# A change to a kernel

A Trainium2 kernel in raw Bass. Each change is traced through the code before it is run; then its result is given, and at the end why.

## The reference

~~~python
import numpy as np
import jax
import jax.numpy as jnp
def _softmax(x, axis=-1):
    return jax.nn.softmax(x, axis=axis)
def _gelu(x):
    return jax.nn.gelu(x, approximate=True)
def _silu(x):
    return jax.nn.silu(x)
def _sigmoid(x):
    return jax.nn.sigmoid(x)
def _layernorm(x, axis=-1, eps=1e-5):
    m = jnp.mean(x, axis=axis, keepdims=True)
    v = jnp.var(x, axis=axis, keepdims=True)
    return (x - m) / jnp.sqrt(v + eps)
def _scatter_add(tgt, idx, src, axis=0):
    return tgt.at[idx].add(src)
def _segment_sum(src, seg, n):
    return jax.ops.segment_sum(src, seg, n)
kernel_name = 'mk_adj_preln_d1_adj_256_915fe2'
def setup_inputs(seed: int = 0):
    np.random.seed(seed)
    _w = jnp.asarray
    def _rec_inputs():
        import jax
        import jax.numpy as jnp
        _gk = jax.random.key(seed)
        x = -0.0005207 + 1.001 * jax.random.normal(jax.random.fold_in(_gk, 1), (8192, 256), jnp.float32)
        _w = (1.0 + jnp.arange(8192, dtype=jnp.float32)) ** -0.5
        _w = _w / _w.mean()
        _pij = jnp.clip(0.00195312 * _w[:, None] * _w[None, :], 0.0, 1.0)
        _a = jax.random.uniform(jax.random.fold_in(_gk, 2), (8192, 8192)) < _pij
        adj = _a.astype(jnp.int32)
        return x, adj
    x, adj = _rec_inputs()
    def _L0_gnn_setup():
        import jax, jax.numpy as jnp
        import numpy as np
        N, D = (8192, 256)
        NEG_BIG = -9000000000000000.0
        key = jax.random.key(seed)
        k1, k2, k3 = jax.random.split(key, 3)
        h = jax.random.normal(k1, (N, D), dtype=jnp.float32)
        adj = jax.random.randint(k2, (N, N), 0, 2, dtype=jnp.int32)
        bound = np.sqrt(6.0 / (2 * D + 1)).astype(np.float32)
        a = jax.random.uniform(k3, (2 * D, 1), dtype=jnp.float32, minval=-bound, maxval=bound)
        return {'h': h, 'adj': adj, 'a': a}
    _L0_gnn_all = _L0_gnn_setup()
    _L0_gnn_in = {k: v for k, v in _L0_gnn_all.items() if k in ('a', )}
    del _L0_gnn_all
    return {
        "x": x,
        "adj": adj,
        "L0_gnn_a": _L0_gnn_in["a"],
    }
def reference(x, adj, L0_gnn_a):
    import jax
    import jax.numpy as jnp
    def _L0_gnn_ref(h, adj, a):
        import jax, jax.numpy as jnp
        import numpy as np
        N, D = (8192, 256)
        NEG_BIG = -9000000000000000.0
        d = h.shape[1]
        h1 = h @ a[:d]
        h2 = h @ a[d:]
        e = jax.nn.leaky_relu(h1 + h2.T, negative_slope=0.01)
        attention = jnp.where(adj > 0, e, NEG_BIG)
        attention = jax.nn.softmax(attention, axis=1)
        return attention @ h
    h = jnp.maximum(_layernorm(x, axis=-1), 0.0)
    x = x + _L0_gnn_ref(h, adj, L0_gnn_a)
    return x
_drawn_inputs = setup_inputs
def setup_inputs(seed=0):
    import zlib
    import numpy as np
    out = dict(_drawn_inputs(seed))
    spreads = {}
    factors = {}
    for name, (base, spread) in spreads.items():
        noise = np.random.default_rng([zlib.crc32(name.encode()), seed]).standard_normal(out[name].shape)
        drawn = base * np.exp(spread * noise) if base else spread * noise
        out[name] = jnp.asarray(drawn.astype(out[name].dtype))
    for name, factor in factors.items():
        out[name] = (out[name] * factor).astype(out[name].dtype)
    return out
~~~

## The kernel

This version passes the check below. Parts that the changes do not touch are left out, as marked.

~~~python
import concourse.bass as bass
from concourse import mybir
from contextlib import ExitStack
from collections import namedtuple
Visit = namedtuple("Visit", "v n0 b c0 its prev pb f pa make phase made nxt head tail dt dt_next deep rest wide pwide")
def masked_graph_attention(nc, x, adj, a, out):
    f32, f32r, i32, i8 = mybir.dt.float32, mybir.dt.float32r, mybir.dt.int32, mybir.dt.int8
    f8 = mybir.dt.float8e5
    ALU = mybir.AluOpType
    ACT = mybir.ActivationFunctionType
    ds = bass.ds
    P = 128
    N, D = x.shape
    G = 4
    BLK = P * G
    NB = N // BLK
    NT = N // P
    CI, PI = 2, 4
    NTOT = NB * NB // CI
    PAIR = 2 * BLK
    WC = D + 2
    HW = WC + 2
    HL, LL = 4, 2
    TAIL = 5
    TINY = 1e-37
    EPS = 1e-5
    SLOPE = 0.01
    HEADROOM = 35.0
    Q = NB // 4
    SH = NB // 2
    NPART = 3 * SH
    NFIN = 2 * SH
    WIDE = NB // CI
    MID, LATE = 0, 4
    N_MID = 2 * 22
    x_w = x.rearrange("(c p e) d -> c p e d", p=P, e=G)
    x_t = x.rearrange("(b t p) d -> b p t d", p=P, t=G)
    out_t = out.rearrange("(b t p) d -> b p t d", p=P, t=G)
    adj_turned = adj.rearrange("(b g r) j -> b r g j", r=32, g=4 * G)
    adj_v = adj.rearrange("(b t p) j -> b p t j", p=P, t=G)
    a_row = a.rearrange("k o -> o k")
    part = nc.dram_tensor("part_sums", (SH, P, G, WC), f32, kind="Internal").ap()
    r_dram = nc.dram_tensor("r_rows", (NB, BLK), f32, kind="Internal").ap()
    r_cols = r_dram.rearrange("c (p e) -> c p e", e=G)
    ctx = ExitStack()
    with ctx:
        def sb(name, shape, dt):
            return ctx.enter_context(nc.sbuf_tensor(name, shape, dt))
        def pb(name, shape, dt):
            return ctx.enter_context(nc.psum_tensor(name, shape, dt))
        def sem(name):
            return ctx.enter_context(nc.semaphore(name))
        h_hi = sb("h_hi", [P, NT, HW], f32r)
        h_lo = sb("h_lo", [P, NT, D], f32r)
        adj_in = sb("adj_in", [P, CI, G, BLK], i32)
        mask8 = sb("mask8", [P, CI, G, BLK], f8)
        x_last = adj_in[:, 0, 0:2, :].rearrange("p u j -> p (u j)").bitcast(f32).rearrange("p (e d) -> p e d", e=G)
        mask_words = mask8[:, :, :, :].rearrange("p c t j -> p (c t j)").bitcast(f32).rearrange(
            "p (c t w) -> p c t w", c=CI, t=G)
        work = sb("work", [P, 8 * BLK + G * WC], f32)
        halves = work[:, 0:10 * BLK].rearrange("p (n j) -> p n j", j=BLK)
        W = halves[:, 2:6, :].rearrange("p (k u) j -> p k (u j)", u=2)
        xo = work[:, 8 * BLK:].rearrange("p (t w) -> p t w", w=WC)
        wide_w = [halves[:, 2:4, :], halves[:, 4:6, :], halves[:, 2:9:6, :], halves[:, 4:10:5, :]]
        deep_w = [halves[:, 2:4, :], halves[:, 4:6, :], halves[:, 6:8, :], halves[:, 1:6:4, :]]
# ... lines 66 to 100 left out
        T = pb("T", [P, CI, BLK], f32)
# ... lines 102 to 108 left out
        s_adj = [sem(f"adj_loaded{i}") for i in range(CI)]
# ... lines 110 to 120 left out
        s_mask = sem("mask_ready")
# ... lines 122 to 126 left out
        s_T = sem("mask_transposed")
        s_turn = [sem(f"adj_turned_loaded{i}") for i in range(CI)]
        s_TV = sem("mask_transposed_by_vector")
# ... lines 130 to 162 left out
        def run(eng, steps, h_made=None, h_summed=None):
            def visit(V):
                if V.its == 2:
                    steps(V, V.n0, V.c0, True, False, False)
                    steps(V, V.n0 + 1, V.c0 + CI, False, True, True)
                else:
                    steps(V, V.n0, V.c0, True, False, False)
                    steps(V, V.n0 + 1, V.c0 + CI, False, True, False)
                    steps(V, V.n0 + 2, V.c0 + 2 * CI, False, False, False, True)
                    with eng.Fori(3, V.its - 1) as it:
                        steps(V, V.n0 + it, V.c0 + it * CI, False, False, False)
                    steps(V, V.n0 + V.its - 1, V.c0 + (V.its - 1) * CI, False, False, True)
            def quarter(v, q, prev, make=None, phase=None, made=None, nxt=None, head=False, turn=False,
                        dt=MID, dt_next=MID, deep=False, wide=False, pwide=False):
                visit(Visit(v=v, n0=2 * v, b=v - SH * q, c0=Q * q, its=Q // CI, prev=prev,
                            pb=SH - 1 if turn else v - 1 - SH * q, f=None,
                            pa=v - SH - 1, make=make, phase=phase, made=made,
                            nxt=v + 1 - SH * q if nxt is None else nxt,
                            head=head, tail=False, dt=dt, dt_next=dt_next, deep=deep, rest=None, wide=wide, pwide=pwide))
            def finals(m, prev):
                n0 = 2 * NPART + (2 + WIDE) * m
                visit(Visit(v=NPART + 2 * m, n0=n0, b=m, c0=NB - Q, its=Q // CI, prev=prev, pb=m + SH - 1, f=2 * m - 1,
                            pa=2 * SH - 1, make=None, phase=None, made=None, nxt=m + SH,
                            head=False, tail=False, dt=LATE, dt_next=LATE, deep=True, rest=m, wide=False, pwide=False))
                tail = isinstance(m, int) and m == SH - 1
                visit(Visit(v=NPART + 2 * m + 1, n0=n0 + 2, b=m + SH, c0=0, its=WIDE, prev="rest", pb=m, f=2 * m,
                            pa=2 * SH + m, make=None, phase=None, made=None, nxt=None if tail else m + 1,
                            head=False, tail=tail, dt=LATE, dt_next=LATE, deep=True, rest=None, wide=False, pwide=False))
            def two(j, q1, q2, prev1, prev2, nxt=None, dt=MID, wide=(False, False, False)):
                quarter(5 + 2 * j, q1, prev1, make=SH + j, phase="early", made=SH - 1 + j, nxt=nxt, dt=dt,
                        wide=wide[1], pwide=wide[0])
                quarter(6 + 2 * j, q2, prev2, make=SH + j, phase="late", turn=q2 != q1, wide=wide[2], pwide=wide[1])
            quarter(0, 0, None, head=True, dt=0, dt_next=0)
            quarter(1, 0, "first", make=Q, phase="whole", dt=0, dt_next=0, wide=True)
            with eng.Fori(2, 5) as v:
                quarter(v, 0, "first", make=v + 3, phase="whole", made=v + 2, dt=0, dt_next=0, wide=True, pwide=True)
            two(0, 0, 0, "first", "first", dt=0, wide=(True, True, True))
            two(1, 0, 1, "first", "first", nxt=0, wide=(True, True, False))
            with eng.Fori(2, 5) as j:
                two(j, 1, 1, "added", "added")
            two(5, 1, 2, "added", "added", nxt=0)
            with eng.Fori(6, 8) as j:
                two(j, 2, 2, "added", "added")
            quarter(21, 2, "added", made=NB - 1, dt_next=LATE)
            if h_made is not None:
                h_made()
            quarter(22, 2, "added", dt=LATE, dt_next=LATE, deep=True)
            quarter(23, 2, "added", nxt=0, dt=LATE, dt_next=LATE, deep=True)
            if h_summed is not None:
                h_summed()
            finals(0, "added")
            with eng.Fori(1, SH - 1) as m:
                finals(m, "full")
            finals(SH - 1, "full")
        @block.sync
        def _(sp):
            def load_x(c, parity, wait):
                if wait:
                    sp.wait_ge(s_z, G * (c - 1))
                sp.dma_start(x_bufs[parity], x_w[c]).then_inc(s_x[parity], 16)
            def load_more_x(c):
                sp.wait_ge(s_z, G * c)
                if isinstance(c, int) and c == Q:
                    sp.wait_ge(s_dot, 2 * G * Q + 2)
                sp.sem_inc(s_lgate, 1)
                sp.dma_start(x_bufs[0], x_w[c]).then_inc(s_x[0], 16)
            def load_adj(b, c, n, kc, wait, dt):
                if wait:
                    sp.wait_ge(s_mask, n * CI + kc - 1)
                    sp.sem_inc(s_lgate, 1)
                for q in range(4 if dt else 0):
                    sp.dma_start(adj_in[32 * q:32 * q + 32, kc, G - dt:G, :],
                                 adj_turned[b, :, 4 * (G - dt):4 * G, ds(c * BLK + q * P, P)]).then_inc(s_turn[kc], 16)
                if dt < G:
                    sp.dma_start(adj_in[:, kc, 0:G - dt, :], adj_v[b, :, 0:G - dt, ds(c * BLK, BLK)]
                                 ).then_inc(s_adj[kc], 16)
            def load_r(V):
                if V.head:
                    sp.wait_ge(s_aps, 1)
                    sp.wait_ge(s_dot, 2 * G * (Q - 1) + 2)
                    sp.wait_ge(s_rd, 16 * 2)
                else:
                    sp.wait_ge(s_rd, 16 * (V.nxt + 1))
                    sp.sem_inc(s_lgate, 1)
                    sp.wait_ge(s_w, PI * V.n0)
                    sp.sem_inc(s_lgate, 1)
                    sp.wait_ge(s_rr, 16 * V.v)
                sp.sem_inc(s_lgate, 1)
                sp.dma_start(r_rep[:, (V.v + 1) % 2, :], r_dram[ds(V.nxt, 1), :].partition_broadcast(P)).then_inc(
                    s_rr, 16)
            def steps(V, n, c, first, second, last, third=False):
                if V.head and first:
                    load_x(0, 0, False)
                    sp.dma_start(r_rep[:, 1, :], a_row.partition_broadcast(P)).then_inc(s_a, 16)
                for kc in range(CI):
                    if V.head and not first:
                        load_x(c + kc, kc, True)
                    if V.head and first and kc == 1:
                        load_x(1, 1, False)
                        sp.dma_start(x_ahead, x_w[2]).then_inc(s_xa, 16)
                    load_adj(V.b, c + kc, n, kc, not (V.head and first), V.dt)
                    if V.phase in ("early", "whole") and first and kc == 0:
                        load_more_x(V.make)
                    if V.nxt is not None and last and kc == (1 if V.head else 0):
                        load_r(V)
            run(sp, steps)
            sp.wait_ge(s_mask, NTOT * CI - 1)
            sp.dma_start(x_last, x_t[NB - 1]).then_inc(s_xlast, 16)
            for t in range(G):
                sp.wait_ge(s_tail, TAIL * (t + 1))
                sp.dma_start(out_t[NB - 1][:, t, :], x_last[:, t, :]).then_inc(s_out, 16)
            sp.wait_ge(s_out, 16 * (NFIN - 1 + G))
        @block.gpsimd
        def _(pool):
# ... lines 277 to 287 left out
            def norm(c, parity):
                pool.wait_ge(s_st, c + 1)
                if not isinstance(c, int) or c > 1:
                    pool.wait_ge(s_z, G * (c - 1) if isinstance(c, int) and c < Q else G * c)
                nc.gpsimd.tensor_tensor(rstd[:, parity, :], mv[:, parity, :, 1], eps[:], ALU.add).then_inc(s_pool, 1)
                if not isinstance(c, int) or c > 0:
                    pool.wait_ge(s_rs, c)
                nc.gpsimd.tensor_tensor(nmean[:], zeros[:], mv[:, parity, :, 0], ALU.subtract)
# ... lines 296 to 338 left out
            def sum_rows(c):
                for e in range(G):
                    pool.wait_ge(s_hs, G * (c - Q) + e + 1)
                    nc.gpsimd.tensor_tensor(hsum[:], hsum[:], hb[:, e, :], ALU.add).then_inc(s_hs, 1)
# ... lines 343 to 353 left out
            def add_prior(V):
                pool.wait_ge(s_prior, 16 * (V.pa + 1))
                pool.wait_ge(s_free, G * V.v)
                for t in range(G):
                    last = nc.gpsimd.tensor_tensor(stage[:, t, :], stage[:, t, :], prior[:, t, :], ALU.add)
                last.then_inc(s_add, 1)
# ... lines 360 to 372 left out
            def steps(V, n, c, first, second, last, third=False):
                if V.head and first:
                    norm(0, 0)
                    shift_of_exps()
                    norm(1, 1)
                    scale_h(0, 0)
                    early_rest_h(0)
                    norm(2, 0)
                    scale_h(1, 1)
                    early_rest_h(1)
                    norm(3, 1)
                if V.head and not first:
                    for m in (2, 3):
                        scale_h(m, m % CI)
                        early_rest_h(m)
                if V.made is not None and first:
                    scale_h(V.made, 0)
                    sum_rows(V.made)
                if V.prev in ("added", "rest") and first:
                    add_prior(V)
                if V.phase in ("early", "whole") and first:
                    norm(V.make, 0)
                if V.made is not None and first:
                    rest_h(V.made, 0)
                if V.prev == "full" and second or V.prev == "rest" and third:
                    for t in range(G):
                        finish(V.f, t)
            run(pool, steps)
        @block.scalar
        def _(act):
            def h_rows(c, parity, tiles):
                h = h_bufs[parity]
                xs = x_bufs[parity]
                if 0 in tiles:
                    act.wait_ge(s_rs, c + 1)
                    if isinstance(c, int) and c < Q:
                        if c == 2:
                            act.wait_ge(s_x[0], 32)
                        if c > 1:
                            act.wait_ge(s_hl, c - 1)
                            act.wait_ge(s_hsum, c - 1)
                    else:
                        act.wait_ge(s_hq, c)
                        act.wait_ge(s_hh, c)
                        if isinstance(c, int) and c == Q:
                            act.wait_ge(s_hsum, Q)
                        else:
                            act.wait_ge(s_hs, G * (c - Q) + 1)
                for e in tiles:
                    nc.scalar.activation(h[:, e, :], xs[:, e, :], ACT.Relu, bias=shift[:, parity, e:e + 1],
                                         scale=rstd[:, parity, e:e + 1]).then_inc(s_z, 1)
            def exps(c, parity):
                k = ds(G * c, G)
                act.wait_ge(s_dot, 2 * G * (c + 1) + 2)
                if isinstance(c, int) and c < Q:
                    if c == 0:
                        act.wait_ge(s_ns, 1)
                    if c > 1:
                        act.wait_ge(s_hl, c - 1)
                else:
                    act.wait_ge(s_hl, c)
                first_r = nc.scalar.activation(r_all[:, k], h12[:, parity, 0, :], ACT.Exp, bias=nn[:], scale=1.0 - SLOPE)
                if isinstance(c, int) and c == 0:
                    first_r.then_inc(s_er, 1)
                nc.scalar.activation(g_all[:, k], h12[:, parity, 1, :], ACT.Exp, bias=nn[:], scale=SLOPE - 1.0)
                nc.scalar.activation(q4[:, parity, :], h12[:, parity, 1, :], ACT.Exp, bias=nn[:]).then_inc(s_ex, 1)
            def store_r(c):
                act.wait_ge(s_ex, c + 1)
                if not isinstance(c, int) or c > 0:
                    act.wait_ge(s_rd, 16 * c)
                act.dma_start(r_cols[c], r_all[:, ds(G * c, G)]).then_inc(s_rd, 16)
            def round_h(c, parity, tiles):
                h = h_bufs[parity]
                if 0 in tiles:
                    act.wait_ge(s_z, G * (c + 1))
                    act.wait_ge(s_ex, c + 1)
                for e in tiles:
                    nc.scalar.activation(h_hi[:, ds(G * c + e, 1), 0:D], h[:, e:e + 1, :], ACT.Copy,
                                         scale=q4[:, parity, e:e + 1])
                if G - 1 in tiles:
                    nc.scalar.activation(h_hi[:, ds(G * c, G), D:D + 1],
                                         q4[:, parity, :].rearrange("p (e o) -> p e o", o=1), ACT.Copy).then_inc(s_hh, 1)
            def early_round_h(m, tiles):
                parity = m % CI
                if 0 in tiles:
                    act.wait_ge(s_z, G * (m + 1))
                    act.wait_ge(s_ex, m + 1)
                    nc.scalar.activation(h_hi[:, G * m:G * (m + 1), D:D + 1],
                                         q4[:, parity, :].rearrange("p (e o) -> p e o", o=1), ACT.Copy).then_inc(s_h0, 1)
                for e in tiles:
                    nc.scalar.activation(h_hi[:, G * m + e:G * m + e + 1, 0:D], h_bufs[parity][:, e:e + 1, :], ACT.Copy,
                                         scale=q4[:, parity, e:e + 1]).then_inc(s_hh if e == G - 1 else s_h0, 1)
            def convert(n, kc, wait, dt):
                if dt < G:
                    act.wait_ge(s_adj[kc], 16 * (n + 1))
                if dt:
                    act.wait_ge(s_turn[kc], 64 * (n - N_MID + 1))
                if dt == G and not (isinstance(n, int) and n == N_MID):
                    act.wait_ge(s_TV, (n - N_MID) * CI + kc - 1)
                elif wait:
                    act.wait_ge(s_T, n * CI + kc - 1)
                act.sem_inc(s_gate, 1)
                nc.scalar.activation(mask8[:, kc, :, :].rearrange("p t j -> p (t j)"),
                                     adj_in[:, kc, :, :].rearrange("p t j -> p (t j)"),
                                     ACT.Sign, bias=mhalf[:, 0:1], scale=1.0, saturate=False).then_inc(s_mask, 1)
            def round_w(g, k, wait, slots=None):
                act.wait_ge(s_w, g + 1)
                if wait:
                    act.wait_ge(s_used, g + 1 - HL)
                if slots is not None:
                    nc.scalar.activation(w_hi[:, k % HL, :].rearrange("p (u j) -> p u j", u=2), slots[k],
                                         ACT.Relu).then_inc(s_hi, 1)
                else:
                    nc.scalar.activation(w_hi[:, k % HL, :], W[:, k % 2, :], ACT.Relu).then_inc(s_hi, 1)
            def evacuate(V):
                if V.prev in ("first", "added"):
                    if isinstance(V.v, int) and V.v == 1:
                        act.wait_ge(s_hl, Q)
                        act.wait_ge(s_hsum, Q)
                    else:
                        act.wait_ge(s_part, 16 * (V.v - 1))
                elif isinstance(V.f, int) and V.f == 0:
                    act.wait_ge(s_part, 16 * NPART)
                else:
# ... lines 497 to 503 left out
            def store_part(V):
                if V.prev == "first":
                    act.wait_ge(s_free, G * V.v)
                    act.dma_start(part[V.pb], stage[:, :, :]).then_inc(s_part, 16)
                else:
                    act.wait_ge(s_add, V.pa + 1)
                    act.dma_start(part[V.pb], stage[:, :, :]).then_inc(s_part, 16)
            def load_prior(pa, b):
                if isinstance(pa, int) and pa == 0:
                    act.wait_ge(s_z, G * Q)
                else:
                    act.wait_ge(s_add, pa)
                act.wait_ge(s_part, 16 * (pa + 1))
                act.dma_start(prior, part[b]).then_inc(s_prior, 16)
            def load_x_again(V):
                if isinstance(V.f, int) and V.f == 0:
                    act.wait_ge(s_z, G * NB)
                else:
                    act.wait_ge(s_out, 16 * V.f)
                act.dma_start(xb[:, :, :], x_t[V.pb]).then_inc(s_xres, 16)
            def normalise(f, t):
                if t == 0:
                    act.wait_ge(s_rinv, f + 1)
                nc.scalar.activation(stage[:, t, 0:D], stage[:, t, 0:D], ACT.Copy, scale=rinv[:, t:t + 1]).then_inc(s_y, 1)
            def store_out(f, b):
                act.wait_ge(s_o, G * (f + 1))
                act.dma_start(out_t[b], xb[:, :, :]).then_inc(s_out, 16)
            def begin():
                act.wait_ge(s_a, 16)
                nc.scalar.activation(a_ps[:, :], r_rep[:, 1, :], ACT.Copy).then_inc(s_aps, 1)
                act.wait_ge(s_const, 1)
                h_rows(0, 0, range(G))
                convert(0, 0, False, 0)
                exps(0, 0)
                act.wait_ge(s_lay, 1)
                nc.scalar.activation(r_rep[:, 0, :], r_first, ACT.Copy).then_inc(s_r0, 1)
                early_round_h(0, [0, 1])
                h_rows(1, 1, [0, 1])
            def head_chunk(m):
                round_w(2 * m, 2 * m % PI, 2 * m >= HL)
                if m == 0:
                    early_round_h(0, [2, 3])
                    store_r(0)
                if m + 1 < Q:
                    h_rows(m + 1, (m + 1) % CI, [2, 3])
                convert((m + 1) // CI, (m + 1) % CI, m > 0, 0)
                round_w(2 * m + 1, (2 * m + 1) % PI, 2 * m + 1 >= HL)
                if m + 1 < Q:
                    exps(m + 1, (m + 1) % CI)
                    if m + 2 < Q:
                        h_rows(m + 2, m % CI, [0, 1])
                    early_round_h(m + 1, range(G))
                    store_r(m + 1)
            def side_work(V, k):
                if V.made is not None:
                    if k == 0:
                        round_h(V.made, 0, [0, 1])
                    if k == 2:
                        round_h(V.made, 0, [2, 3])
                        store_r(V.made)
                if V.prev is not None:
                    if k == 1:
                        evacuate(V)
                if V.phase == "whole":
                    if k == 3:
                        h_rows(V.make, 0, [0, 1])
                    if k == 4:
                        h_rows(V.make, 0, [2, 3])
                if V.phase == "early":
                    if k == 6:
                        h_rows(V.make, 0, [0, 1])
                    if k == 7:
                        h_rows(V.make, 0, [2, 3])
                if V.phase in ("whole", "late") and k == 7:
                    exps(V.make, 0)
                if V.prev in ("first", "added") and k == 4:
                    store_part(V)
                if V.prev == "added" and k == 0:
                    load_prior(V.pa, V.pb)
                if V.rest is not None and k == 5:
                    load_prior(2 * SH + V.rest, V.rest)
                if V.prev == "full":
                    if k == 2:
                        load_x_again(V)
                    if 3 <= k < 3 + G:
                        normalise(V.f, k - 3)
                if V.prev == "rest":
                    if k == 0 and not (isinstance(V.f, int) and V.f == 0):
                        store_out(V.f - 1, V.pb + SH - 1)
                    if k == 5:
                        load_x_again(V)
                    if 2 * PI <= k < 2 * PI + G:
                        normalise(V.f, k - 2 * PI)
                    if k == 3 * PI:
                        store_out(V.f, V.pb)
            def steps(V, n, c, first, second, last, third=False):
                if V.head and first:
                    begin()
                if V.head:
                    for m in (c, c + 1):
                        head_chunk(m)
                    return
                for k in range(PI):
                    kc = k // 2
                    if k % 2 == 0 and not (V.tail and last and kc == 1):
                        convert(n + (kc + 1) // CI, (kc + 1) % CI, True, V.dt_next if last and kc == 1 else V.dt)
                    round_w(n * PI + k, k, True, deep_w if V.deep else wide_w if V.wide else None)
                    if first:
                        side_work(V, k)
                    if second:
                        side_work(V, PI + k)
                    if third:
                        side_work(V, 2 * PI + k)
                    if last and V.its > 2:
                        side_work(V, 3 * PI + k)
            def mean():
                act.wait_ge(s_hm, 1)
                act.wait_ge(s_hl, NB)
                nc.scalar.activation(hmean, hs_acc, ACT.Copy, scale=1.0 / N).then_inc(s_mean, 1)
            run(act, steps, h_summed=mean)
        @block.vector
        def _(dve):
            def stats(c, parity, loaded, tiles):
                ahead = isinstance(c, int) and c == 2
                xs = x_ahead if ahead else x_bufs[parity]
                if 0 in tiles:
                    if ahead:
                        dve.wait_ge(s_xa, 16)
                    else:
                        dve.wait_ge(s_x[parity], 16 * loaded)
                    if not isinstance(c, int) or c > 1:
                        dve.wait_ge(s_rs, c - 1 if isinstance(c, int) and c < Q else c)
                for e in tiles:
                    last = nc.vector.bn_stats(bst[:, parity, e, :], xs[:, e, :])
                if G - 1 in tiles:
                    last.then_inc(s_bn, 1)
                    dve.wait_ge(s_bn, c + 1)
                    dve.sem_inc(s_vgate, 1)
                    for e in range(G):
                        last = nc.vector.bn_aggr(mv[:, parity, e, :], bst[:, parity, e, :])
                    last.then_inc(s_st, 1)
            def scores(c, parity, tiles, into=None, free=None):
                h = h_bufs[parity]
                early = isinstance(c, int) and c < Q
                out = [xo[:, 0, 0:D], xo[:, 1, 0:D]]
                if early:
                    out = [xb[:, 0, :], xb[:, 1, :]] if c == Q - 1 else [r_rep[:, 1, 0:D], r_rep[:, 1, D:2 * D]]
                if into is not None:
                    out = into
                if 0 in tiles:
                    if early:
                        if c > 1:
                            dve.wait_ge(s_ex, c - 1)
                    else:
                        dve.wait_ge(s_ex, c)
                for e in tiles:
                    dve.wait_ge(s_z, G * c + e + 1)
                    for j in range(2):
                        dve.wait_ge(s_dot, 2 * G * c + 2 * e + j + 1)
                        if free is not None and j == 1:
                            dve.wait_ge(s_lo, free)
                        nc.vector.scalar_tensor_tensor(out[j], h[:, e, :], 1.0, a_ps[:, j * D:(j + 1) * D],
                                                       ALU.mult, ALU.mult, accum_out=h12[:, parity, j, e:e + 1]
                                                       ).then_inc(s_dot, 1)
            def transpose_mask(V, n, kc):
                g = n * CI + kc
                t = G - V.dt
                if V.dt < G:
                    dve.wait_ge(s_T, g + 1)
                else:
                    dve.wait_ge(s_mask, g + 1)
                dve.sem_inc(s_vgate, 1)
                nc.vector.transpose(T[:, kc, t * P:], mask_words[:, kc, t:G, :]).then_inc(s_TV, 1)
            def weights(V, c, c_tot, g, k, wait, enter=False, scored=None):
                if V.dt < G:
                    dve.wait_ge(s_T, c_tot + 1)
                if V.dt:
                    dve.wait_ge(s_TV, c_tot - CI * N_MID + 1)
                if wait and not V.wide and (not V.deep or enter):
                    dve.wait_ge(s_lo, g - 1)
                if enter and V.deep and k == 2:
                    dve.wait_ge(s_hl, NB)
                if enter and V.wide and k == 2:
                    dve.wait_ge(s_z, G * Q)
                for u in (1, 0) if V.wide else (0, 1):
                    e = 2 * (k % 2) + u
                    if V.wide and u == 1:
                        dve.wait_ge(s_lo, g - 1 if enter else g - 3)
                    if V.wide and u == 0:
                        dve.wait_ge(s_lo, g - 1)
                        if scored is not None:
                            dve.wait_ge(s_dot, scored)
                    if V.deep and not enter and u == 0:
                        dve.wait_ge(s_lo, g - 3)
                    if V.deep and not enter and u == 1 and k % 2 == 1:
                        dve.wait_ge(s_lo, g - 1)
                    out = deep_w[k][:, u, :] if V.deep else wide_w[k][:, u, :] if V.wide else W[:, k % 2, u * BLK:(u + 1) * BLK]
                    last = nc.vector.scalar_tensor_tensor(out, r_rep[:, V.v % 2, :],
                                                          g_all[:, ds(G * c + e, 1)], T8[:, k // 2, e, :],
                                                          ALU.max, ALU.mult)
                last.then_inc(s_w, 1)
            def subtract(g, k, wait, slots=None):
                dve.wait_ge(s_hi, g + 1)
                if wait:
                    dve.wait_ge(s_used, g + 1 - LL)
                if slots is not None:
                    nc.vector.scalar_tensor_tensor(w_lo[:, k % LL, :].rearrange("p (u j) -> p u j", u=2), slots[k], 0.0,
                                                   w_hi[:, k % HL, :].bitcast(f32).rearrange("p (u j) -> p u j", u=2),
                                                   ALU.max, ALU.subtract).then_inc(s_lo, 1)
                else:
                    nc.vector.scalar_tensor_tensor(w_lo[:, k % LL, :], W[:, k % 2, :], 0.0,
                                                   w_hi[:, k % HL, :].bitcast(f32),
                                                   ALU.max, ALU.subtract).then_inc(s_lo, 1)
            def denominators(V):
# ... lines 718 to 722 left out
                if not isinstance(f, int) or f > 0:
                    dve.wait_ge(s_y, G * f)
                    dve.wait_ge(s_o, G * f)
                nc.vector.tensor_tensor(dsum[:], stage[:, :, D], stage[:, :, D + 1], ALU.add).then_inc(s_den, 1)
                dve.wait_ge(s_den, 3 * f + 1)
                nc.vector.tensor_scalar(zrow[:], dsum[:], 0.0, None, ALU.is_equal).then_inc(s_den, 1)
                dve.wait_ge(s_den, 3 * f + 2)
                nc.vector.tensor_tensor(den[:], zrow[:], dsum[:], ALU.add).then_inc(s_den, 1)
                dve.wait_ge(s_den, 3 * f + 3)
                nc.vector.reciprocal(rinv[:], den[:]).then_inc(s_rinv, 1)
            stats(0, 0, 1, range(G))
            dve.wait_ge(s_a, 16)
# ... lines 735 to 743 left out
            def side_work(V, k, g):
                def row_sums(e):
                    if V.wide:
                        if isinstance(V.v, int) and V.v == 1 and e == 0:
                            dve.wait_ge(s_hsum, Q)
                        scores(V.make, 0, [e], [hs_ps[:, D:2 * D], wide_w[e][:, 0, 0:D]], g - 1)
                    else:
                        scores(V.make, 0, [e])
                if V.phase == "whole":
                    if k == 1:
                        stats(V.make, 0, V.make - 1, [0, 1])
                    if k == 2:
                        stats(V.make, 0, V.make - 1, [2, 3])
                    if k >= 4:
                        row_sums(k - 4)
                if V.phase == "early" and 1 <= k <= 4:
                    stats(V.make, 0, V.make - 1, [k - 1])
                if V.phase == "late" and k >= 4:
                    if k == 4 and V.prev == "added":
                        dve.wait_ge(s_add, V.pa + 1)
                    row_sums(k - 4)
                if (V.prev, k) in (("full", 3), ("rest", 7)):
                    denominators(V)
            def steps(V, n, c, first, second, last, third=False):
                if first and not V.head:
                    dve.wait_ge(s_rr, 16 * V.v)
                enter = first and isinstance(V.v, int) and V.v in (1, 22)
                for k in range(PI):
                    kc = k // 2
                    g = n * PI + k
                    if V.head:
                        m = c + kc if V.head else None
                        dve.wait_ge(s_ex, m + 1)
                        weights(V, m, n * CI + kc, g, k, not (first and k < 2))
                        if m + 1 < Q:
                            scores(m + 1, (kc + 1) % CI, [0, 1] if k % 2 == 0 else [2, 3])
                        if g == 2:
                            stats(3, 1, 2, range(G))
                        subtract(g, k, not (first and k < LL))
                    else:
                        if V.dt and k % 2 == 0:
                            transpose_mask(V, n, kc)
                        if not (isinstance(V.v, int) and V.v == 1 and first and k < 2):
                            subtract(g - 2, (k + 2) % 4, True,
                                     deep_w if V.deep and not (enter and k < 2)
                                     else wide_w if (V.pwide if first and k < 2 else V.wide) else None)
                        if first:
                            side_work(V, k, g)
                        if second:
                            side_work(V, PI + k, g)
                        scored = V.wide and second and V.phase in ("whole", "late")
                        weights(V, c + kc, n * CI + kc, g, k, True, enter,
                                2 * G * V.make + 2 * k + 4 if scored else None)
            run(dve, steps)
            for k in range(2, 4):
                subtract(NTOT * PI - 4 + k, k, True, deep_w)
            dve.wait_ge(s_xlast, 16)
            dve.wait_ge(s_mean, 1)
            dve.wait_ge(s_o, G * (NFIN - 1))
            for t in range(G):
                if t < G - 1:
# ... lines 805 to 808 left out
                d_hi, d_lo = acc[:, t, D:D + 1], acc[:, t, D + 1:WC]
                nc.vector.tensor_scalar(zrow[:, col], d_hi, d_lo, 0.0, ALU.add, ALU.is_equal).then_inc(s_tail, 1)
                nc.vector.tensor_scalar(den[:, col], d_hi, d_lo, TINY, ALU.add, ALU.max).then_inc(s_tail, 1)
                dve.wait_ge(s_tail, TAIL * t + 1)
                nc.vector.scalar_tensor_tensor(x_last[:, t, :], hmean, zrow[:, col], x_last[:, t, :],
                                               ALU.mult, ALU.add).then_inc(s_tail, 1)
                dve.wait_ge(s_tail, TAIL * t + 2)
                nc.vector.reciprocal(rinv[:, col], den[:, col]).then_inc(s_tail, 1)
                dve.wait_ge(s_tail, TAIL * t + 4)
                nc.vector.scalar_tensor_tensor(x_last[:, t, :], acc[:, t, 0:D], rinv[:, col], x_last[:, t, :],
                                               ALU.mult, ALU.add).then_inc(s_tail, 1)
        @block.tensor
        def _(pe):
            pe.wait_ge(s_const, 1)
            def transpose_mask(n, kc, wait, dt):
                g = n * CI + kc
                if dt == G:
                    return
                pe.wait_ge(s_mask, g + 1)
                if wait:
                    pe.wait_ge(s_w, 2 * (g - 1))
                for t in range(G - dt):
                    last = nc.tensor.transpose(T[:, kc, t * P:(t + 1) * P], mask_words[:, kc, t, :], ident[:])
                last.then_inc(s_T, 1)
            def lay_out_first_r():
                pe.wait_ge(s_er, 1)
                cells = r_first.rearrange("p (q e) -> p e q", e=G)
                for e in range(G):
                    last = nc.tensor.transpose(cells[:, e, :], r_all[:, e:e + 1].to_broadcast([P, P]), ident[:])
                last.then_inc(s_lay, 1)
            def sum_h(c, parity):
                h = h_bufs[parity]
                pe.wait_ge(s_z, G * (c + 1))
                for e in range(G):
                    last = nc.tensor.matmul(hs_acc, ones, h[:, e, :], start=c == 0 and e == 0,
                                            stop=False, skip_group_check=True)
                last.then_inc(s_hsum, 1)
            def add_row_sums():
                pe.wait_ge(s_hs, G * (NB - Q) + 1)
                nc.tensor.matmul(hs_acc, ones, hsum[:], start=False, stop=True,
                                 skip_group_check=True).then_inc(s_hm, 1)
            def row_tile(c, k, t, start, stop):
                for u in range(2):
# ... lines 852 to 871 left out
            def last_products(c, g, k):
# ... lines 873 to 878 left out
                for t in range(2):
                    row_tile(c, k + 1, t, False, True).then_inc(s_acc, 1)
                row_tile(c, k, 2, False, False)
                row_tile(c, k + 1, 2, False, True).then_inc(s_acc, 1)
                row_tile(c, k, 3, False, False).then_inc(s_used, 1)
                row_tile(c, k + 1, 3, False, True).then_inc(s_used, 1)
            def steps(V, n, c, first, second, last, third=False):
                if V.head and first:
                    transpose_mask(0, 0, False, 0)
                    lay_out_first_r()
                    sum_h(0, 0)
                if first and not V.head and V.its == 2:
                    pe.wait_ge(s_hl, V.c0 + Q)
                for k in range(PI):
                    kc = k // 2
                    m = c + kc if V.head else None
                    if V.head and k % 2 == 0:
                        if m > 0:
                            transpose_mask((m + 1) // CI, (m + 1) % CI, True, 0)
                        pe.wait_ge(s_l0, m + 1)
                    elif V.head:
                        pe.wait_ge(s_hl, m + 1)
                    if V.tail and last and kc == 1:
                        if k == 2:
                            last_products(c + kc, n * PI + k, k)
                        continue
                    products(V, c + kc, n * PI + k, k, first and k == 0, last and k == PI - 1)
                    if V.head and m == 0 and k == 0:
                        transpose_mask(0, 1, False, 0)
                    if k % 2 == 0 and not V.head and not (V.tail and last):
                        transpose_mask(n + 1, kc, True, V.dt_next if last else V.dt)
                    if V.head and k % 2 == 1 and m + 1 < Q:
                        sum_h(m + 1, (m + 1) % CI)
                    if V.head and k % 2 == 1 and m + 1 == Q:
                        transpose_mask(n + 1, 1, True, 0)
            run(pe, steps, h_made=add_row_sums)
_INS = ['x', 'adj', 'L0_gnn_a']
def kernel(**inputs):
    import numpy as _np
    import concourse.bacc as _bacc
# ... lines 919 to 922 left out
    for name in _INS:
        v = _np.ascontiguousarray(inputs[name])
        arrays[f"in_{name}_dram"] = v
        args.append(nc.dram_tensor(f"in_{name}_dram", v.shape, _mybir.dt.from_np(v.dtype), kind="ExternalInput").ap())
    shape = inputs["x"].shape
    args.append(nc.dram_tensor("out_dram", shape, _mybir.dt.from_np(_np.dtype("float32")), kind="ExternalOutput").ap())
    masked_graph_attention(nc, *args)
    r = _run(nc, [arrays], core_ids=[0])
    return r.results[0]["out_dram"]
~~~

## The check

Each version is built for the chip and then run in the instruction-level simulator with its race detector on. The run must end, and the outputs must be finite and agree with the reference within bounds. A version can fail by a data race, a semaphore race, a deadlock, NaN or inf, wrong values, a read of memory that it has not written, or a refusal by the build. The simulator fills memory that was never written with NaN and refuses most reads of bytes that still belong to an earlier tile.

## Change 1, to the kernel above

~~~diff
--- before.py
+++ after.py
@@ -31,8 +31,14 @@
     NPART = 3 * SH
     NFIN = 2 * SH
     WIDE = NB // CI
-    MID, LATE = 0, 4
+    PLAIN, ALT, LATE = (0, 0), (0, 4), (4, 4)
+    N_ALT = 2 * 5
     N_MID = 2 * 22
+    FIRST_TURNED = (N_MID, N_ALT)
+    def count_turned_by_tensor(n, kc, form):
+        return n * CI + kc + 1 if form == PLAIN else n + N_ALT + 1
+    def count_turned_by_vector(n, kc, form):
+        return n - N_ALT + 1 if form == ALT else N_MID - N_ALT + (n - N_MID) * CI + kc + 1
     x_w = x.rearrange("(c p e) d -> c p e d", p=P, e=G)
     x_t = x.rearrange("(b t p) d -> b p t d", p=P, t=G)
     out_t = out.rearrange("(b t p) d -> b p t d", p=P, t=G)
@@ -173,7 +179,7 @@
                         steps(V, V.n0 + it, V.c0 + it * CI, False, False, False)
                     steps(V, V.n0 + V.its - 1, V.c0 + (V.its - 1) * CI, False, False, True)
             def quarter(v, q, prev, make=None, phase=None, made=None, nxt=None, head=False, turn=False,
-                        dt=MID, dt_next=MID, deep=False, wide=False, pwide=False):
+                        dt=ALT, dt_next=ALT, deep=False, wide=False, pwide=False):
                 visit(Visit(v=v, n0=2 * v, b=v - SH * q, c0=Q * q, its=Q // CI, prev=prev,
                             pb=SH - 1 if turn else v - 1 - SH * q, f=None,
                             pa=v - SH - 1, make=make, phase=phase, made=made,
@@ -188,15 +194,15 @@
                 visit(Visit(v=NPART + 2 * m + 1, n0=n0 + 2, b=m + SH, c0=0, its=WIDE, prev="rest", pb=m, f=2 * m,
                             pa=2 * SH + m, make=None, phase=None, made=None, nxt=None if tail else m + 1,
                             head=False, tail=tail, dt=LATE, dt_next=LATE, deep=True, rest=None, wide=False, pwide=False))
-            def two(j, q1, q2, prev1, prev2, nxt=None, dt=MID, wide=(False, False, False)):
+            def two(j, q1, q2, prev1, prev2, nxt=None, dt=ALT, wide=(False, False, False)):
                 quarter(5 + 2 * j, q1, prev1, make=SH + j, phase="early", made=SH - 1 + j, nxt=nxt, dt=dt,
                         wide=wide[1], pwide=wide[0])
                 quarter(6 + 2 * j, q2, prev2, make=SH + j, phase="late", turn=q2 != q1, wide=wide[2], pwide=wide[1])
-            quarter(0, 0, None, head=True, dt=0, dt_next=0)
-            quarter(1, 0, "first", make=Q, phase="whole", dt=0, dt_next=0, wide=True)
+            quarter(0, 0, None, head=True, dt=PLAIN, dt_next=PLAIN)
+            quarter(1, 0, "first", make=Q, phase="whole", dt=PLAIN, dt_next=PLAIN, wide=True)
             with eng.Fori(2, 5) as v:
-                quarter(v, 0, "first", make=v + 3, phase="whole", made=v + 2, dt=0, dt_next=0, wide=True, pwide=True)
-            two(0, 0, 0, "first", "first", dt=0, wide=(True, True, True))
+                quarter(v, 0, "first", make=v + 3, phase="whole", made=v + 2, dt=PLAIN, dt_next=PLAIN, wide=True, pwide=True)
+            two(0, 0, 0, "first", "first", wide=(True, True, True))
             two(1, 0, 1, "first", "first", nxt=0, wide=(True, True, False))
             with eng.Fori(2, 5) as j:
                 two(j, 1, 1, "added", "added")
@@ -231,11 +237,10 @@
                     sp.wait_ge(s_mask, n * CI + kc - 1)
                     sp.sem_inc(s_lgate, 1)
                 for q in range(4 if dt else 0):
-                    sp.dma_start(adj_in[32 * q:32 * q + 32, kc, G - dt:G, :],
-                                 adj_turned[b, :, 4 * (G - dt):4 * G, ds(c * BLK + q * P, P)]).then_inc(s_turn[kc], 16)
-                if dt < G:
-                    sp.dma_start(adj_in[:, kc, 0:G - dt, :], adj_v[b, :, 0:G - dt, ds(c * BLK, BLK)]
-                                 ).then_inc(s_adj[kc], 16)
+                    sp.dma_start(adj_in[32 * q:32 * q + 32, kc, :, :],
+                                 adj_turned[b, :, :, ds(c * BLK + q * P, P)]).then_inc(s_turn[kc], 16)
+                if not dt:
+                    sp.dma_start(adj_in[:, kc, :, :], adj_v[b, :, :, ds(c * BLK, BLK)]).then_inc(s_adj[kc], 16)
             def load_r(V):
                 if V.head:
                     sp.wait_ge(s_aps, 1)
@@ -260,7 +265,7 @@
                     if V.head and first and kc == 1:
                         load_x(1, 1, False)
                         sp.dma_start(x_ahead, x_w[2]).then_inc(s_xa, 16)
-                    load_adj(V.b, c + kc, n, kc, not (V.head and first), V.dt)
+                    load_adj(V.b, c + kc, n, kc, not (V.head and first), V.dt[kc])
                     if V.phase in ("early", "whole") and first and kc == 0:
                         load_more_x(V.make)
                     if V.nxt is not None and last and kc == (1 if V.head else 0):
@@ -462,15 +467,20 @@
                 for e in tiles:
                     nc.scalar.activation(h_hi[:, G * m + e:G * m + e + 1, 0:D], h_bufs[parity][:, e:e + 1, :], ACT.Copy,
                                          scale=q4[:, parity, e:e + 1]).then_inc(s_hh if e == G - 1 else s_h0, 1)
-            def convert(n, kc, wait, dt):
-                if dt < G:
+            def convert(n, kc, wait, form):
+                if form[kc]:
+                    act.wait_ge(s_turn[kc], 64 * (n - FIRST_TURNED[kc] + 1))
+                else:
                     act.wait_ge(s_adj[kc], 16 * (n + 1))
-                if dt:
-                    act.wait_ge(s_turn[kc], 64 * (n - N_MID + 1))
-                if dt == G and not (isinstance(n, int) and n == N_MID):
-                    act.wait_ge(s_TV, (n - N_MID) * CI + kc - 1)
+                was = form
+                if isinstance(n, int) and n == N_ALT and form == ALT:
+                    was = PLAIN
+                if isinstance(n, int) and n == N_MID:
+                    was = ALT
+                if wait and was[kc]:
+                    act.wait_ge(s_TV, count_turned_by_vector(n - 1, kc, was))
                 elif wait:
-                    act.wait_ge(s_T, n * CI + kc - 1)
+                    act.wait_ge(s_T, count_turned_by_tensor(n - 1, kc, was))
                 act.sem_inc(s_gate, 1)
                 nc.scalar.activation(mask8[:, kc, :, :].rearrange("p t j -> p (t j)"),
                                      adj_in[:, kc, :, :].rearrange("p t j -> p (t j)"),
@@ -533,7 +543,7 @@
                 nc.scalar.activation(a_ps[:, :], r_rep[:, 1, :], ACT.Copy).then_inc(s_aps, 1)
                 act.wait_ge(s_const, 1)
                 h_rows(0, 0, range(G))
-                convert(0, 0, False, 0)
+                convert(0, 0, False, PLAIN)
                 exps(0, 0)
                 act.wait_ge(s_lay, 1)
                 nc.scalar.activation(r_rep[:, 0, :], r_first, ACT.Copy).then_inc(s_r0, 1)
@@ -546,7 +556,7 @@
                     store_r(0)
                 if m + 1 < Q:
                     h_rows(m + 1, (m + 1) % CI, [2, 3])
-                convert((m + 1) // CI, (m + 1) % CI, m > 0, 0)
+                convert((m + 1) // CI, (m + 1) % CI, m > 0, PLAIN)
                 round_w(2 * m + 1, (2 * m + 1) % PI, 2 * m + 1 >= HL)
                 if m + 1 < Q:
                     exps(m + 1, (m + 1) % CI)
@@ -666,19 +676,14 @@
                                                        ALU.mult, ALU.mult, accum_out=h12[:, parity, j, e:e + 1]
                                                        ).then_inc(s_dot, 1)
             def transpose_mask(V, n, kc):
-                g = n * CI + kc
-                t = G - V.dt
-                if V.dt < G:
-                    dve.wait_ge(s_T, g + 1)
-                else:
-                    dve.wait_ge(s_mask, g + 1)
+                dve.wait_ge(s_mask, n * CI + kc + 1)
                 dve.sem_inc(s_vgate, 1)
-                nc.vector.transpose(T[:, kc, t * P:], mask_words[:, kc, t:G, :]).then_inc(s_TV, 1)
-            def weights(V, c, c_tot, g, k, wait, enter=False, scored=None):
-                if V.dt < G:
-                    dve.wait_ge(s_T, c_tot + 1)
-                if V.dt:
-                    dve.wait_ge(s_TV, c_tot - CI * N_MID + 1)
+                nc.vector.transpose(T[:, kc, :], mask_words[:, kc, :, :]).then_inc(s_TV, 1)
+            def weights(V, c, n, g, k, wait, enter=False, scored=None):
+                if V.dt[k // 2]:
+                    dve.wait_ge(s_TV, count_turned_by_vector(n, k // 2, V.dt))
+                else:
+                    dve.wait_ge(s_T, count_turned_by_tensor(n, k // 2, V.dt))
                 if wait and not V.wide and (not V.deep or enter):
                     dve.wait_ge(s_lo, g - 1)
                 if enter and V.deep and k == 2:
@@ -774,14 +779,14 @@
                     if V.head:
                         m = c + kc if V.head else None
                         dve.wait_ge(s_ex, m + 1)
-                        weights(V, m, n * CI + kc, g, k, not (first and k < 2))
+                        weights(V, m, n, g, k, not (first and k < 2))
                         if m + 1 < Q:
                             scores(m + 1, (kc + 1) % CI, [0, 1] if k % 2 == 0 else [2, 3])
                         if g == 2:
                             stats(3, 1, 2, range(G))
                         subtract(g, k, not (first and k < LL))
                     else:
-                        if V.dt and k % 2 == 0:
+                        if V.dt == LATE and k % 2 == 0:
                             transpose_mask(V, n, kc)
                         if not (isinstance(V.v, int) and V.v == 1 and first and k < 2):
                             subtract(g - 2, (k + 2) % 4, True,
@@ -792,7 +797,9 @@
                         if second:
                             side_work(V, PI + k, g)
                         scored = V.wide and second and V.phase in ("whole", "late")
-                        weights(V, c + kc, n * CI + kc, g, k, True, enter,
+                        if V.dt == ALT and k == 1:
+                            transpose_mask(V, n, 1)
+                        weights(V, c + kc, n, g, k, True, enter,
                                 2 * G * V.make + 2 * k + 4 if scored else None)
             run(dve, steps)
             for k in range(2, 4):
@@ -906,7 +913,7 @@
                     if V.head and m == 0 and k == 0:
                         transpose_mask(0, 1, False, 0)
                     if k % 2 == 0 and not V.head and not (V.tail and last):
-                        transpose_mask(n + 1, kc, True, V.dt_next if last else V.dt)
+                        transpose_mask(n + 1, kc, True, (V.dt_next if last else V.dt)[kc])
                     if V.head and k % 2 == 1 and m + 1 < Q:
                         sum_h(m + 1, (m + 1) % CI)
                     if V.head and k % 2 == 1 and m + 1 == Q:
~~~

### Trace

1. Hunks in diff order.
   - Constants: `PLAIN, ALT, LATE = (0, 0), (0, 4), (4, 4)`, `N_ALT = 10`, `N_MID = 44`, `FIRST_TURNED = (44, 10)`, and two count functions for `s_T` and `s_TV`.
   - `quarter` and `two`: default `dt`/`dt_next` become ALT. Quarters 0 to 4 pass PLAIN for both, and `two(0, ...)` loses `dt=0`.
   - SP: `load_adj` takes `V.dt[kc]` and loads the whole `adj_in[:, kc]` either turned (`s_turn[kc]`) or plain (`s_adj[kc]`).
   - ACT: `convert` waits by form. `begin` and `head_chunk` pass PLAIN.
   - DVE: `transpose_mask` writes all of `T[:, kc, :]`, now also at k == 1 in ALT. `weights` waits on `s_TV` or `s_T` by form.
   - PE: `transpose_mask(n + 1, kc, True, (V.dt_next if last else V.dt)[kc])`.

2. Sizes and trips. N = 8192, so NB = 16, Q = 4, SH = 8, CI = 2, PI = 4. Each quarter v covers n = 2v and 2v + 1. Quarters 0 to 4 are n = 0..9, quarter 5 (`two(0)`, first half) starts at n = 10, and quarter 22 starts at n = 44. T is [128, 2, 512] f32, so one kc is 2048 bytes per partition, the size of a PSUM bank.

3. SP loads. For (10,0), `V.dt[0]` is 0, so the plain load goes to `s_adj[0]`, which reaches 16*11. For (10,1), `V.dt[1]` is 4: four DMAs of 16 add 64 to `s_turn[1]`. Convert waits for 64*(10-10+1) = 64. At (44,0) the first turned load of kc 0 gives `s_turn[0]` = 64, and `FIRST_TURNED[0]` = 44 asks for 64. Each buffer reload waits `s_mask >= n*CI + kc - 1`, which is the preceding tile of the same kc converted. These counts agree.

4. ACT `convert` at the first boundary. In quarter 4, last step (n = 9), k = 2 calls `convert(10, 0, True, V.dt_next)` with PLAIN. It waits `s_adj[0] >= 176` and `s_T >= 9*2+0+1 = 19`: the (9,0) transpose. PLAIN and ALT agree for kc 0, so nothing is lost there. In quarter 5, n = 10 is a Python int, so `convert(10, 1, True, ALT)` sets `was = PLAIN` and waits `s_T >= 20`, which is (9,1). The next, `convert(11, 1)`, waits `s_TV >= 1`. ACT's look-ahead across a quarter only concerns kc 0, so ACT is correctly placed.

5. Does PE's look-ahead also concern only kc 0? No: `if k % 2 == 0 ... transpose_mask(n + 1, kc, ...)` runs for k = 0 and k = 2, so the last step of a quarter transposes both tiles of the next quarter under `dt_next`. The loop `Fori(2, 5)` includes v = 4 and gives `dt_next=PLAIN`. At n = 9:
   - k = 0: `transpose_mask(10, 0, True, 0)`. Wanted; `s_T` becomes 21.
   - k = 2: `transpose_mask(10, 1, True, PLAIN[1] = 0)`. The guard `if dt == G: return` does not fire. PE waits `s_mask >= 22` and `s_w >= 40`, then writes four transposes to `T[:, 1, 0:512]` and raises `s_T` to 22.

6. DVE on the same tile: quarter 5, n = 10, `V.dt == ALT and k == 1` calls `transpose_mask(V, 10, 1)`. It waits `s_mask >= 22` and writes `T[:, 1, :]`, `s_TV` becoming 1. So two engines write the same bank from the same `mask_words[:, 1]`, both released by the same ACT increment.

7. Does another wait order those two writes? DVE before it runs `subtract(39, ...)`, wanting `s_hi >= 40` from ACT and `s_used >= 38`, which is PE's product 37 done. PE's extra transpose follows product 38 in PE order, so `s_used >= 38` does not cover it. DVE's `weights` for g = 40 wants `s_T >= 21`, which is (10,0), issued earlier. Its side work at k = 1 is `stats(V.make, ...)`, with `s_x` and `s_rs` waits that involve no mask transpose. In the other direction, PE waits only `s_mask >= 22` and `s_w >= 40`; the DVE transpose comes after w group 40 and raises `s_TV`, on which PE has no printed wait. No edge exists either way. The Trainium skill's PSUM page says that two different engines touching one bank and quadrant together raise a collision, with no arbitration.

8. Readers of that bank: `weights` for n = 10, k = 2 waits `s_TV >= 10-10+1 = 1` only, so DVE may read `T8[:, 1, ...]` while PE is still writing. PE's output would also be in the wrong layout, since that tile was loaded turned for the 32 by 32 block transpose.

9. Later consequence on `s_T`. ALT expects `n + N_ALT + 1`: 21 for (10,0), 22 for (11,0). The stray transpose supplies 22 itself, so `weights` at n = 11, k = 0 can pass before PE's (11,0) transpose is done. The count stays one high for n = 11..43. `s_T` is raised by PE alone in its program order, so this shows as an early reader of T rather than two competing incrementers.

10. Could the stray transpose hang? `s_mask` 22 comes from ACT at n = 10, k = 0, before `round_w(40)`. That convert needs `s_T >= 20` and `s_turn[1] >= 64`, neither behind the stray transpose. An extra increment cannot starve a `wait_ge`. No cycle follows.

11. Second boundary. Quarter 21 passes `dt_next=LATE`; PE at n = 43 gets 4 for both tiles and returns. `convert(44,0)` uses `was = ALT` and waits `s_T >= 43+11 = 54`. `convert(44,1)` waits `s_TV >= 34`. LATE (44,0) counts 34+0+1 = 35, the 35th DVE transpose. This end is consistent, which confirms that only the first boundary lacks a matching `dt_next`.

12. DVE overwriting T[:,1] after its own reads of (9,1): `s_mask >= 22` follows ACT's `round_w(39)`, which waited `s_w >= 40`. That orders the reads first. The transpose operands are f32 views of SBUF into f32 PSUM, the form LATE already uses, so a build refusal has no support here.

13. `products` and `row_tile` are partly left out; the finding rests on PE's printed transpose helper and call. Forecast: before n = 10 the waits equal the old ones. At (10,1) PE and DVE write `T[:, 1]` with no order, on every schedule. That is met ahead of the early `s_T` reads and of any wrong value, so the race detector should report a data race on PSUM.

Verdict before the run: it fails with a data race (chance of passing: 4 in 100).

### Result

The version failed with a data race.

~~~text
PsumBankConflict: PSUM bank conflict (core 0): DVE WRITE(T) and the earlier PE WRITE(T) both use PSUM bank 5, partitions 0-31, and nothing orders them: the earlier instruction is PE instruction #1044 and engine DVE is only synchronized with PE instructions through #1016.
Prior Instruction I-9190 :  PE Matmult out=[dt.float32@T_set+896:[[1024, 128], [1, 128]]] in=[dt.float32@ident_set:[[128, 128], [1, 128]], dt.float32@mask8_set+896:[[1024, 128], [1, 128]]] start_tensor_calc=True stop_tensor_calc=True is_transpose=True tile_size=(128, 128) tile_position=(0, 0)  update:S[mask_transposed]++1
Current Instruction I-5764 : DVE StreamTranspose out=[dt.float32@T_set+512:[[1024, 128], [1, 512]]] in=[dt.float32@mask8_set+512:[[1024, 128], [1, 512]]]  update:S[mask_transposed_by_vector]++1
~~~

## Trying a fix

Step 5 found it, with steps 6 and 7: PE's `T_set+896` is t = 3 of kc 1 at (10,1), and DVE's `T_set+512` starts that tile. PE #1044 lies beyond #1016. Quarter 4 must pass `dt_next=ALT`; peeling it keeps `N_ALT` and quarters 2 and 3 unchanged.

~~~diff
--- before.py
+++ after.py
@@ -201,6 +201,7 @@
             quarter(0, 0, None, head=True, dt=PLAIN, dt_next=PLAIN)
             quarter(1, 0, "first", make=Q, phase="whole", dt=PLAIN, dt_next=PLAIN, wide=True)
-            with eng.Fori(2, 5) as v:
+            with eng.Fori(2, 4) as v:
                 quarter(v, 0, "first", make=v + 3, phase="whole", made=v + 2, dt=PLAIN, dt_next=PLAIN, wide=True, pwide=True)
+            quarter(4, 0, "first", make=7, phase="whole", made=6, dt=PLAIN, dt_next=ALT, wide=True, pwide=True)
             two(0, 0, 0, "first", "first", wide=(True, True, True))
             two(1, 0, 1, "first", "first", nxt=0, wide=(True, True, False))
~~~

At n = 9 PE still transposes (10,0), raising `s_T` to 21, but returns for (10,1), leaving that bank to DVE. The (11,0) transpose then supplies 22, as counted. `convert(10, 0)` under ALT still takes `was = PLAIN` and waits for 19. The peeled visit makes v, make and made plain integers; the printed special cases name none of 4, 6 or 7. Left-out branches remain a small risk, as does a fault hidden in later ALT quarters. Chance of passing: 88 in 100.

The patched version passed the check.

The run bears out that the stray write at (10,1) was the fault, and the check met no other behind it; the patched version was not run on a chip. This cures the fault, since the stray writer is gone and no wait was added. Nothing of the change is given up, and ALT still starts at n = 10. No other boundary needs mending: quarter 21 already passes `dt_next=LATE`. The left-out branches raised no error in the check.

## Why change 1 failed

The rule is that PE takes the mode of tile n + 1 from `dt_next` in a quarter's last step, while DVE takes it from `V.dt` one step later, so the two must agree. Before the change every quarter up to 21 used `dt` 0 and PE alone wrote `T`; the one boundary had its `dt_next=LATE`.

A run on a chip could go wrong too (none was made): the Trainium skill's PSUM page gives two engines in one bank and quadrant at the same time a collision error, and PE's result, if it lands last, leaves the wrong layout in `T`.

The trace in hindsight. The trace's forecast was right. Step 5 decided it, by following `dt_next` through the loop trip v = 4; steps 6 and 7 supplied the unordered pair. Step 11's "consistent" holds for the modes only: with the stray increment of step 9 still in `s_T`, the 54 that `convert(44,0)` waits for is reached already at (42,0), one transpose early. The message bears out step 7's claim that no edge runs from that transpose to DVE. The early reads of steps 8 and 9 were not reached by the failing run. The patched version has neither: (10,0) makes `s_T` 21, (11,0) makes it 22 = 11 + 10 + 1, and (43,0) makes it 54. `products` and `row_tile` are partly left out, so that `s_used` rises once per product is read from the waits and from `last_products`; the message agrees with it.

To carry over. When a per-phase mode decides which engine writes a buffer, and another engine works one step ahead under a separate "next" mode, check at each phase boundary that the earlier phase's "next" value equals the later phase's mode for each tile that the look-ahead reaches, including the last trip of a loop.
